# A change to a kernel

A Trainium2 kernel in raw Bass. Each change is traced through the code before it is run; then its result is given, and at the end why.

## The inputs

From the reference program:

~~~python
kernel_name = 'mk_early_fusion_embed_d1_tok_img768_r4_8785c7'
~~~

The reference program's inputs, by name, type and shape:

~~~text
x: float32 [64, 3, 224, 224]
x_txt: int32 [64, 77]
L0_tok_W: float32 [192, 768]
L0_tok_b: float32 [192]
L0_tok_class_token: float32 [192]
L0_tok_pos_emb: float32 [197, 192]
L0_txt_emb: float32 [8000, 192]
L0_txt_Wq: float32 [64, 192]
L0_txt_bq: float32 [192]
L0_txt_Wk: float32 [64, 192]
L0_txt_bk: float32 [192]
L0_txt_Wv: float32 [64, 192]
L0_txt_bv: float32 [192]
L0_txt_Wf: float32 [192, 192]
L0_txt_bf: float32 [192]
L0_txt_g1: float32 [192]
L0_txt_b1: float32 [192]
L0_txt_g2: float32 [192]
L0_txt_b2: float32 [192]
L0_attn_Wq: float32 [192, 256]
L0_attn_Wk: float32 [192, 256]
L0_attn_Wv: float32 [192, 256]
L0_attn_Wo: float32 [256, 192]
L0_attn_Wg: float32 [192, 192]
L0_ffn_ln_w: float32 [192]
L0_ffn_w_router: float32 [192, 16]
L0_ffn_wi: float32 [16, 192, 768]
L0_ffn_wo: float32 [16, 768, 192]
~~~

## The kernel

This version passes the check below. Parts that the changes do not touch are left out, as marked.

~~~python
from contextlib import ExitStack
import numpy as np
import concourse.bass as bass
from concourse import mybir
F32 = mybir.dt.float32
I32 = mybir.dt.int32
BF16 = mybir.dt.bfloat16
ALU = mybir.AluOpType
ACT = mybir.ActivationFunctionType
AX = mybir.AxisListType
ds = bass.ds
BATCH = 64
TXT = 77
IMG = 196
SEQ = 1 + IMG + TXT
D = 192
D0, D1 = 128, 64
# ... lines 18 to 20 left out
TH = 12
HD = D // TH
SLICE = D // 3
# ... lines 24 to 33 left out
NC_ = 3
PADT = C_OFF[2] + CH
KD = D // 96
AH, AD = 4, 64
DIM = AH * AD
AT0, AT1, AT2 = 0, SEQ, SEQ + (SEQ - C_OFF[1])
ATW = AT2 + C_LEN[2]
EXP = 16
CAP = 64
REGION = BATCH * CAP
TILE = 128
TILES = -(-BATCH * SEQ // TILE) + EXP
# ... lines 46 to 48 left out
F = 768
FC = F // 128
class Chain:
    def __init__(self, engine, sem):
        self.engine, self.sem, self.base, self.n = engine, sem, 0, 0
    def step(self, instruction):
        instruction.then_inc(self.sem, 1)
        self.n += 1
    def settle(self):
        self.engine.wait_ge(self.sem, self.base + self.n)
# ... lines 59 to 64 left out
class Scope:
    def __init__(self, nc, ctx, prefix):
        self.nc, self.ctx, self.prefix = nc, ctx, prefix
    def sb(self, name, shape, dt=F32):
        return self.ctx.enter_context(self.nc.sbuf_tensor(f"{self.prefix}_{name}", shape, dt))
    def ps(self, name, shape, dt=F32):
        return self.ctx.enter_context(self.nc.psum_tensor(f"{self.prefix}_{name}", shape, dt))
    def sem(self, name):
        return self.ctx.enter_context(self.nc.semaphore(f"{self.prefix}_{name}"))
def text_phase(nc, io, txt, ident, sems):
    with ExitStack() as ctx:
        S = Scope(nc, ctx, "t")
        S.sem = lambda name: sems.sem(f"t_{name}")
# ... lines 78 to 87 left out
        wv = S.sb("wv", [128, D])
        wf = S.sb("wf", [128, 2, D])
        vecs = S.sb("vecs", [128, 5, 2])
        hqk = S.sb("hqk", [128, 2, 2 * TXT])
        hv = S.sb("hv", [128, 2, 2 * TXT])
        q_sb = S.sb("q", [128, 2, 3, 2 * TXT])
        k_sb = S.sb("k", [128, 2, 3, 2 * TXT])
        v_sb = S.sb("v", [128, 4, 2 * D])
# ... lines 96 to 105 stand in the diff
        minus_half = S.sb("minus_half", [128, 2])
        shift = S.sb("shift", [128, 2])
        aff1 = S.sb("aff1", [128, 2, 2])
        aff2 = S.sb("aff2", [128, 2, 2])
        tb = S.sb("tb", [128, 2, 2, FCOL])
        ps_s = S.ps("scores", [128, 4, 512])
        ps_pt = S.ps("probsT", [128, 2, 512])
# ... lines 113 to 120 stand in the diff
        rows_turned, embedded, cleared = S.sem("rows_turned"), S.sem("embedded"), S.sem("cleared")
        aff1_ready, aff2_ready = S.sem("aff1_ready"), S.sem("aff2_ready")
        var_ready, rstd_ready = S.sem("var_ready"), S.sem("rstd_ready")
        base_low, base_high = S.sem("base_low"), S.sem("base_high")
        staged, projected, q_made, k_made = S.sem("staged"), S.sem("projected"), S.sem("q_made"), S.sem("k_made")
# ... lines 126 to 133 stand in the diff
        PAIRS = BATCH // 2
        def cols(b, n=1):
            return ds(b * TXT, n * TXT)
# ... lines 137 to 148 stand in the diff
        LOADS = 9
        @block.sync
        def _(sp):
            sp.dma_start(ids[:], io["ids"]).then_inc(loaded, 16)
            sp.dma_start(pos[:], io["pos"]).then_inc(loaded, 16)
            sp.dma_start(wqk[:], io["wqk"]).then_inc(loaded, 16)
            sp.dma_start(qk_bias[:], io["qk_bias"]).then_inc(loaded, 16)
# ... lines 156 to 161 stand in the diff
        def _(pool):
            pool.memset(minus_half[:], -0.5).then_inc(const_ready, 1)
            pool.wait_ge(const_ready, 1)
            pool.wait_ge(ids_ready, 1)
            with pool.Fori(0, BATCH // (2 * GATHERS)) as j:
                for par in range(2):
                    b = 2 * GATHERS * j + par * GATHERS
                    pool.wait_ge(rows_turned, b + GATHERS)
                    pool.tensor_copy(ids_now[:, par, :], ids_ok[:, ds(b, GATHERS)]).then_inc(ids_copied, 1)
                    pool.wait_ge(ids_copied, 2 * j + par + 1)
                    pool.sem_inc(passed_pool, 1)
                    for g in range(GATHERS):
                        pool.indirect_dma_start(
                            out=rows[:, par, g, :], out_offset=None, in_=io["emb"],
                            in_offset=bass.IndirectOffsetOnAxis(ap=ids_now[:, par, g:g + 1], axis=0),
                        ).then_inc(gathered[par], 16)
# ... lines 178 to 195 stand in the diff
                carry(pool, passed_pool)
                stage(0, 0)
                stage(2, 1)
                turns(pool, layer, turn)
                for k in range(2):
                    pool.wait_ge(var_ready, 2 * layer + k + 1)
                    pool.tensor_tensor(rstd[:], var_eps[:], minus_half[:], ALU.pow).then_inc(rstd_ready, 1)
# ... lines 203 to 209 stand in the diff
                    a = act.activation(q_sb[:, par, c, :], ps_q[:, 2 * c * TXT:2 * (c + 1) * TXT], ACT.Relu,
                                       bias=qk_bias[:, 0, c:c + 1], scale=float(D) ** -0.5)
                a.then_inc(q_made, 1)
            def k_relu(pair, par):
                act.wait_ge(projected, pair + 1)
                for c in range(3):
                    a = act.activation(k_sb[:, par, c, :], ps_k[:, 2 * c * TXT:2 * (c + 1) * TXT], ACT.Relu,
                                       bias=qk_bias[:, 1, c:c + 1])
                a.then_inc(k_made, 1)
            def v_relu(n, slot):
                act.wait_ge(v_projected, n + 2)
                for i in range(2):
# ... lines 222 to 240 stand in the diff
                act.activation(h[:, 0, :], h[:, 0, :], ACT.Identity, scale=aff2[:, 0, 0:1],
                               bias=aff2[:, 1, 0:1]).then_inc(base_low, 1)
                q_relu(pair0, 0)
                k_relu(pair0, 0)
                v_relu(n0, 0)
                turns(act, layer, turn)
                act.wait_ge(aff1_ready, layer + 1)
                with act.Fori(0, FSTEPS // 2) as j:
                    for par in range(2):
                        q = 2 * j + par
                        act.wait_ge(u_made, layer * FSTEPS + q + 1)
                        act.activation(tb[:, par, 0, :], h[:, 0, ds(q * FCOL, FCOL)], ACT.Identity,
                                       scale=aff1[:, 0, 0:1], bias=aff1[:, 1, 0:1])
                        act.activation(tb[0:D1, par, 1, :], h[0:D1, 1, ds(q * FCOL, FCOL)], ACT.Identity,
                                       scale=aff1[0:D1, 0, 1:2], bias=aff1[0:D1, 1, 1:2]).then_inc(t_ready, 1)
            act.wait_ge(aff2_ready, LAYERS + 1)
            with act.Fori(0, FSTEPS // 2) as j:
                for par in range(2):
                    q = 2 * j + par
                    act.wait_ge(y_stored, 4 * q + 4)
                    act.activation(tb[:, par, 0, :], h[:, 0, ds(q * FCOL, FCOL)], ACT.Identity,
                                   scale=aff2[:, 0, 0:1], bias=aff2[:, 1, 0:1])
                    act.activation(tb[0:D1, par, 1, :], h[0:D1, 1, ds(q * FCOL, FCOL)], ACT.Identity,
                                   scale=aff2[0:D1, 0, 1:2], bias=aff2[0:D1, 1, 1:2]).then_inc(y_ready, 1)
# ... lines 265 to 271 stand in the diff
                    pe.wait_ge(gathered[par], GATHERS * (16 * j + 16))
                    for g in range(GATHERS):
                        pe.wait_ge(embedded, 2 * GATHERS * j + par * GATHERS + g + 1)
                        pe.transpose(ps_s[:, g % 2, 0:TXT], rows[:, par, g, 0:D0], ident[0:TXT, 0:TXT])
                        pe.transpose(ps_s[0:D1, g % 2, TXT:2 * TXT], rows[:, par, g, D0:D], ident[0:TXT, 0:TXT]).then_inc(rows_turned, 1)
            def project(pair, par):
                pe.wait_ge(staged, pair + 1)
                for c in range(3):
                    t = slice(2 * c * TXT, 2 * (c + 1) * TXT)
                    pe.matmul(ps_q[:, t], wqk[0:SLICE, c, :], hqk[0:SLICE, par, :], start=True, stop=True)
                    mm = pe.matmul(ps_k[:, t], wqk[SLICE:128, c, :], hqk[SLICE:128, par, :], start=True, stop=True)
# ... lines 283 to 290 stand in the diff
                    for r in range(4):
                        g = slice(32 * r, 32 * r + 32)
                        mm = pe.matmul(ps_s[0:TXT, r, c * TXT:(c + 1) * TXT], q_sb[g, k // 2, c, t], k_sb[g, k // 2, c, t],
                                       start=True, stop=True)
                mm.then_inc(scored, 1)
            def turn_scores(par):
# ... lines 297 to 327 stand in the diff
                        pe.wait_ge(k_made, pair + 1)
                    if has(b, -1):
                        pe.wait_ge(lower_done, n)
                    scores(k)
# ... lines 332 to 339 stand in the diff
                    if has(b, -2):
                        pe.wait_ge(exp_done, n - 1)
                    turn_scores((k + 1) % 2)
# ... lines 343 to 349 stand in the diff
                if k % 2 == 1 and has(b, 1):
# ... lines 351 to 356 stand in the diff
                turns(pe, layer, turn)
                with pe.Fori(0, FSTEPS // 2) as j:
                    for par in range(2):
                        pe.wait_ge(t_ready, layer * FSTEPS + 2 * j + par + 1)
                        lo, hi = tb[:, par, 0, :], tb[:, par, 1, :]
                        pe.matmul(ps_s[:, par, 0:FCOL], wf[:, 0, 0:D0], lo, start=True, stop=False)
                        pe.matmul(ps_s[:, par, 0:FCOL], wf[:, 1, 0:D0], hi, start=False, stop=True)
                        pe.matmul(ps_s[0:D1, 2 + par, 0:FCOL], wf[:, 0, D0:D], lo, start=True, stop=False)
                        pe.matmul(ps_s[0:D1, 2 + par, 0:FCOL], wf[:, 1, D0:D], hi, start=False, stop=True).then_inc(f_ready, 1)
            with pe.Fori(0, FSTEPS // 2) as j:
                for par in range(2):
                    pe.wait_ge(y_ready, 2 * j + par + 1)
                    for k in range(4):
                        t = slice(k * TXT, (k + 1) * TXT)
                        pe.wait_ge(y_stored, 8 * j + 4 * par + k + 7)
                        pe.transpose(ps_s[0:TXT, k % 2, 0:D0], tb[:, par, 0, t], ident[:])
                        pe.transpose(ps_s[0:TXT, k % 2, D0:D], tb[0:D1, par, 1, t], ident[0:D1, 0:D1]).then_inc(y_turned, 1)
        @block.vector
        def _(dve):
# ... lines 376 to 381 stand in the diff
            dve.memset(one_cols[:, 1, HD:2 * HD], 1.0).then_inc(cleared, 1)
            dve.sem_inc(embedded, 2)
            dve.sem_inc(u_made, 2)
            dve.sem_inc(y_stored, 8)
            dve.wait_ge(loaded, 16 * LOADS)
            ch.step(dve.tensor_scalar(ids_low[:], ids[:], 0.0, float(VOCAB), ALU.is_lt, ALU.mult))
            ch.settle()
            ch.step(dve.tensor_tensor(ids_wrapped[:], ids[:], ids_low[:], ALU.add))
# ... lines 390 to 396 left out
            with dve.Fori(0, BATCH // 2) as j:
                for par in range(2):
                    b = 2 * j + par
                    dve.wait_ge(rows_turned, b + 2 * GATHERS + 1)
                    dve.scalar_tensor_tensor(out=h[:, 0, cols(b)], in0=ps_s[:, par, 0:TXT], scalar=2.0,
                                             in1=pos[:, 0, :], op0=ALU.mult, op1=ALU.add)
                    dve.scalar_tensor_tensor(out=h[0:D1, 1, cols(b)], in0=ps_s[0:D1, par, TXT:2 * TXT], scalar=2.0,
                                             in1=pos[0:D1, 1, :], op0=ALU.mult, op1=ALU.add).then_inc(embedded, 1)
            dve.wait_ge(embedded, BATCH + 2)
            dve.sem_inc(aff2_ready, 1)
            wide = [TXT, 4, 3, TXT]
            def lower(n, par):
                s = ps_s[0:TXT, :, 0:SC].rearrange("p r (c t) -> p r c t", c=3)
                dve.wait_ge(scored, n + 1)
                dve.tensor_reduce(out=top[:, par, :, :], in_=s, axis=AX.X, op=ALU.max).then_inc(topped, 1)
# ... lines 412 to 438 stand in the diff
                ch.settle()
                dve.tensor_scalar(var_eps[:], mv[:, :, 1], BN_EPS, None, ALU.add).then_inc(var_ready, 1)
                dve.wait_ge(rstd_ready, n)
                ch.step(dve.tensor_tensor(aff[:, 0, :], vecs[:, which, :], rstd[:], ALU.mult))
                ch.settle()
                ch.step(dve.tensor_tensor(shift[:], mv[:, :, 0], aff[:, 0, :], ALU.mult))
                ch.settle()
                dve.tensor_tensor(aff[:, 1, :], vecs[:, which + 1, :], shift[:], ALU.subtract).then_inc(ready, 1)
            for layer in range(LAYERS):
                dve.wait_ge(aff2_ready, layer + 1)
# ... lines 449 to 457 stand in the diff
                        dve.wait_ge(f_ready, layer * FSTEPS + q + 1)
                        dve.scalar_tensor_tensor(out=h[:, 0, ds(q * FCOL, FCOL)], in0=ps_s[:, par, 0:FCOL], scalar=vecs[:, 0, 0:1],
                                                 in1=tb[:, par, 0, :], op0=ALU.add, op1=ALU.add)
                        dve.scalar_tensor_tensor(out=h[0:D1, 1, ds(q * FCOL, FCOL)], in0=ps_s[0:D1, 2 + par, 0:FCOL],
                                                 scalar=vecs[0:D1, 0, 1:2], in1=tb[0:D1, par, 1, :], op0=ALU.add,
                                                 op1=ALU.add).then_inc(u_made, 1)
                        dve.wait_ge(u_made, layer * FSTEPS + q + 3)
                        dve.bn_stats(out=stats[:, 0, ds(q, 1), :], in_=h[:, 0, ds(q * FCOL, FCOL)])
                        dve.bn_stats(out=stats[0:D1, 1, ds(q, 1), :], in_=h[0:D1, 1, ds(q * FCOL, FCOL)]).then_inc(u_ready, 1)
                dve.wait_ge(u_ready, (layer + 1) * FSTEPS)
                dve.sem_inc(passed_dve, 1)
                affine(aff2, FSTEPS, 3, 2 * layer + 2, aff2_ready)
            with dve.Fori(0, BATCH // 2) as j:
                for par in range(2):
                    b = 2 * j + par
                    dve.wait_ge(y_turned, b + 1)
                    dve.tensor_copy(txt[:, ds(b, 1), :], ps_s[0:TXT, par, 0:D]).then_inc(y_stored, 1)
def carry(engine, sem):
    engine.sem_inc(sem, 1)
def fusion_phase(nc, io, out, txt, ident, rows_dram, table_dram, run, sems):
    with ExitStack() as ctx:
        S = Scope(nc, ctx, "f")
        S.sem = lambda name: sems.sem(f"f_{name}")
# ... lines 481 to 486 left out
        wv = S.sb("wv", [128, KD, DIM])
# ... lines 488 to 512 left out
        at = S.sb("at", [128, AH, ATW])
# ... lines 514 to 529 left out
        slot = S.sb("slot", [CH, 2, NC_], I32)
        ob = S.sb("ob", [CH, 2, NC_, D])
        B = [S.ps(f"bank{n}", [128, 512]) for n in range(8)]
        loaded, made, filled = S.sem("loaded"), S.sem("made"), S.sem("filled")
        xk_in = [S.sem("xk_in0"), S.sem("xk_in1")]
        rows_out = [S.sem("rows_out0"), S.sem("rows_out1")]
        slots_out = [S.sem("slots_out0"), S.sem("slots_out1")]
        (tok_done, h_ready, text_ready, var1, rstd1, ln1, xT_turned, xT_lo, xT_hi, qk_done, qk_read, fm,
         vg_done, vg_ready, at_done, masked, num_done, o_ready, oT_turned, oT_ready, oT_high, y_done, h2_ready,
         var2, rstd2, rms_ready, l_ready, normed, base_ready, nT_turned, nT_ready, lg_done, ex_in, ex_ready,
         rp_ready, hot_ready, cum_done, slots_ready, ob_ready, pool_chain, chain, passed_dve, passed_pool) = (S.sem(n) for n in (
# ... lines 541 to 555 left out
        passed_sp = S.sem("passed_sp")
# ... lines 557 to 559 left out
        def _(sp):
            sp.dma_start(wt[:], io["w_tok"]).then_inc(loaded, 16)
            sp.dma_start(posb[:], io["pos_emb"]).then_inc(loaded, 16)
            sp.dma_start(bias[:], io["tok_bias"]).then_inc(loaded, 16)
            for t, n in ((wq, "a_wq"), (wk, "a_wk"), (wv, "a_wv"), (wg, "a_wg")):
                sp.dma_start(t[:], io[n]).then_inc(loaded, 16)
            sp.dma_start(wo[:], io["a_wo"].rearrange("(k p) n -> p k n", p=128)).then_inc(loaded, 16)
            sp.dma_start(wr[:], io["w_router"]).then_inc(loaded, 16)
            sp.dma_start(lnw[:], io["ln_w"].partition_broadcast(CH)).then_inc(loaded, 16)
            sp.dma_start(mask[:], io["mask"]).then_inc(loaded, 16)
            sp.dma_start(rank[:], io["rank"]).then_inc(loaded, 16)
            sp.wait_ge(made, MADE)
            sp.dma_start(table_dram.rearrange("(p n) o -> p (n o)", p=128), pad_ids[:]).then_inc(filled, 16)
            def load_patches(b, p2):
                sp.wait_ge(tok_done, b + 1)
                carry(sp, passed_sp)
                sp.dma_start(xk[:, p2, :, :].rearrange("p k t -> p (k t)"),
                             io["patches"][ds(b, 1), :, :].rearrange("b p n -> (b p) n")).then_inc(xk_in[p2], 16)
# ... lines 578 to 600 left out
        def _(pool):
# ... lines 602 to 614 left out
            def turn(i, p4, a, b1, b2, c, d):
                p2 = p4 % 2
                if c:
                    pool.wait_ge(var2, i - 2)
                    pool.tensor_tensor(rs2[:], ve2[:], minus_half[:], ALU.pow).then_inc(rstd2, 1)
                    pool.wait_ge(rstd2, i - 2)
                    ch.step(pool.tensor_tensor(ms1[:], mv2[:, :, 1], rs2[:], ALU.mult))
                    ch.settle()
                    ch.step(pool.tensor_tensor(ms2[:], ms1[:], rs2[:], ALU.mult))
                    ch.settle()
                    carry(pool, passed_pool)
                    ch.step(pool.tensor_scalar(ms3[:], ms2[:], 1e-6, None, ALU.add))
                    ch.settle()
                    pool.tensor_tensor(rms[:], ms3[:], minus_half[:], ALU.pow).then_inc(rms_ready, 1)
                if a:
                    pool.wait_ge(var1, i + 1)
                    pool.tensor_tensor(rs1[:], ve1[:], minus_half[:], ALU.pow).then_inc(rstd1, 1)
                if c:
                    q = 1 - p2
                    pool.wait_ge(normed, i - 2)
                    pool.tensor_tensor(rt[:, q, :, D:2 * D], h[:, (p4 + 1) % 4, :, :], ln2[:], ALU.add).then_inc(base_ready, 1)
                if d:
                    pool.wait_ge(slots_ready, i - 2)
                    carry(pool, passed_pool)
                    for n in range(NC_):
                        rows = slice(0, C_LEN[n])
                        pool.indirect_dma_start(
                            out=table_dram, out_offset=bass.IndirectOffsetOnAxis(ap=slot[rows, p2, n:n + 1], axis=0),
                            in_=tid_i[rows, p2, n:n + 1], in_offset=None,
                            bounds_check=EXP * REGION - 1, oob_is_err=False).then_inc(slots_out[p2], 16)
                if c:
                    q = 1 - p2
                    pool.wait_ge(rp_ready, i - 2)
                    carry(pool, passed_pool)
                    for n in range(NC_):
                        mm = pool.tensor_scalar(ob[:, q, n, :], rt[:, q, n, 0:D], rt[:, q, n, 2 * D:2 * D + 1], None, ALU.mult)
                    ch.step(mm)
                    ch.settle()
                    pool.tensor_tensor(ob[:, q, :, :], ob[:, q, :, :], rt[:, q, :, D:2 * D], ALU.add).then_inc(ob_ready, 1)
# ... lines 654 to 668 left out
        def _(act):
            act.wait_ge(made, MADE)
            def turn(i, p4, a, b1, b2, c, d):
                p2 = p4 % 2
                if a:
                    if not isinstance(i, int) or i >= 4:
                        act.wait_ge(l_ready, i - 3)
                        act.wait_ge(base_ready, i - 3)
                    act.activation(h[0:TXT, p4, 2, :], txt[:, ds(i, 1), :].rearrange("p b n -> p (b n)"), ACT.Copy).then_inc(text_ready, 1)
                if b1:
                    q = 1 - p2
                    for n in range(4):
                        act.wait_ge(qk_done, 4 * (i - 1) + n + 1)
                        act.wait_ge(fm, 4 * (i - 1) + n + 1)
                        act.activation(e_sb[:, n, :], B[3 + n][:, 0:SEQ], ACT.Exp)
                        act.activation(r_sb[:, n, :], B[3 + n][:, 0:SEQ], ACT.Relu).then_inc(qk_read, 1)
                if c:
                    act.wait_ge(nT_turned, i - 2)
                    act.activation(nT[0:96, 0, 0:SEQ], B[1][0:96, 0:SEQ], ACT.Copy)
                    act.activation(nT[0:96, 1, 0:SEQ], B[2][0:96, 0:SEQ], ACT.Copy).then_inc(nT_ready, 1)
                if b1:
                    act.wait_ge(vg_done, 4 * (i - 1) + 1)
                    act.activation(va[0:CH, q, 0:2, :, 0:AD], B[3][0:CH, :].rearrange("p (c h e) -> p c h e", c=2, h=AH), ACT.Copy).then_inc(vg_ready, 1)
                    act.wait_ge(vg_done, 4 * (i - 1) + 2)
                    act.activation(va[0:CH, q, 2, :, 0:AD], B[4][0:CH, 0:DIM].rearrange("p (h e) -> p h e", h=AH), ACT.Copy).then_inc(vg_ready, 1)
                    act.wait_ge(vg_done, 4 * (i - 1) + 3)
                    act.activation(th[:, q, 0:2, :], B[5][0:CH, 0:2 * D].rearrange("p (c n) -> p c n", c=2), ACT.Tanh, scale=0.5).then_inc(vg_ready, 1)
                    act.wait_ge(vg_done, 4 * (i - 1) + 4)
                    act.activation(th[:, q, 2, :], B[6][0:CH, 0:D], ACT.Tanh, scale=0.5).then_inc(vg_ready, 1)
                if a:
                    act.wait_ge(xT_turned, i + 1)
                    act.activation(xT[0:96, p2, 0, 0:SEQ], B[1][0:96, 0:SEQ], ACT.Copy).then_inc(xT_lo, 1)
                if b2:
                    act.wait_ge(oT_turned, i - 1)
                    act.activation(oT[:, 0, 0:SEQ], B[1][:, 0:SEQ], ACT.Copy).then_inc(oT_ready, 1)
                if c:
                    act.wait_ge(ex_in, i - 2)
                    act.activation(ex[:], less[:], ACT.Exp).then_inc(ex_ready, 1)
            turns(act, turn)
        @block.tensor
        def _(pe):
# ... lines 710 to 797 left out
            def turn(i, p4, a, b1, b2, c, d):
# ... lines 799 to 858 left out
        def _(dve):
# ... lines 860 to 873 left out
            def turn(i, p4, a, b1, b2, c, d):
# ... lines 875 to 877 left out
                def masks(first):
                    for n in range(first, first + 4):
# ... lines 880 to 882 left out
                        dve.tensor_tensor(at[0:CH, hh, lo:hi], B[3 + n % 4][0:CH, 0:hi - lo], mask[:, lo:hi], ALU.mult).then_inc(masked, 1)
                if c:
# ... lines 885 to 894 left out
                    dve.tensor_scalar(ve2[:], mv2[:, :, 1], LN_EPS, None, ALU.add).then_inc(var2, 1)
                if a:
# ... lines 897 to 899 left out
                    dve.tensor_tensor(h[:, p4, 0:2, :], B[0][0:CH, 0:2 * D].rearrange("p (c n) -> p c n", c=2), posb[:],
                                      ALU.add).then_inc(h_ready, 1)
# ... lines 902 to 912 left out
                    dve.tensor_scalar(ve1[:], mv1[:, :, 1], LN_EPS, None, ALU.add).then_inc(var1, 1)
# ... lines 914 to 920 left out
                if b1:
                    for n in range(4):
                        dve.wait_ge(qk_read, 4 * (i - 1) + n + 1)
                        dve.scalar_tensor_tensor(out=qk[:, q2, n, 0:SEQ], in0=e_sb[:, n, :], scalar=1.0, in1=r_sb[:, n, :],
                                                 op0=ALU.min, op1=ALU.add).then_inc(fm, 1)
                if b2:
                    masks(0)
                if c:
                    dve.wait_ge(l_ready, i - 2)
                    dve.wait_ge(rms_ready, i - 2)
                    if not isinstance(i, int) or i >= 5:
                        dve.wait_ge(rows_out[q2], 48 * (i - 3 - (1 - p2)) if not isinstance(i, int) else 96 * ((i - 3) // 2))
# ... lines 933 to 938 left out
                if d:
# ... lines 940 to 954 left out
                    if not isinstance(i, int) or i >= 6:
                        dve.wait_ge(slots_out[p2], 24 * (i - 4 - p2) if not isinstance(i, int) else 48 * ((i - 4) // 2))
                    dve.tensor_copy(tid_i[:, p2, :], tid[:])
                    dve.tensor_tensor(slot[:, p2, :], slot0[:], over[:], ALU.add).then_inc(slots_ready, 1)
# ... lines 959 to 982 left out
                if c:
# ... lines 984 to 999 left out
                    dve.reciprocal(rt[:, q2, :, 2 * D:2 * D + 1].rearrange("p c o -> p (c o)"), esum[:]).then_inc(rp_ready, 1)
                if b2:
# ... lines 1002 to 1007 left out
                    dve.scalar_tensor_tensor(out=h[:, (p4 + 2) % 4, :, :], in0=gated[:], scalar=0.5, in1=h[:, (p4 + 2) % 4, :, :],
                                             op0=ALU.mult, op1=ALU.add).then_inc(h2_ready, 1)
# ... lines 1010 to 1022 left out
def moe_phase(nc, io, out, ident, rows_dram, table_dram, run, sems):
    with ExitStack() as ctx:
        S = Scope(nc, ctx, "m")
        S.sem = lambda name: sems.sem(f"m_{name}")
# ... lines 1027 to 1038 left out
        expert_i, offs_i = S.sb("expert_i", [1, TILES], I32), S.sb("offs_i", [1, TILES], I32)
        offs = S.sb("offs", [1, TILES])
        NB = 9
        AHEAD = 5
        NW = 3
        idt = S.sb("ids", [TILE, NB], I32)
        g = S.sb("rows", [TILE, NB, ROW])
        wi = S.sb("wi", [128, NW, F + F // 2])
# ... lines 1047 to 1055 left out
        loaded, small, made, tiles_ready = S.sem("loaded"), S.sem("small"), S.sem("made"), S.sem("tiles_ready")
        ids_in = [S.sem(f"ids_in{n}") for n in range(NB)]
        rows_in = [S.sem(f"rows_in{n}") for n in range(NB)]
        rows_out = [S.sem(f"rows_out{n}") for n in range(NB)]
        w_in = [S.sem(f"w_in{n}") for n in range(NW)]
        (x_turned, xa_ready, xr_ready, up_done, hT_lo, hT_hi, y_done, finished, chain, passed_sp, passed_pool) = (S.sem(n) for n in (
# ... lines 1062 to 1066 left out
        def _(sp):
            sp.dma_start(below[:], io["below"]).then_inc(small, 16)
            sp.dma_start(tnum[:], io["tnum"]).then_inc(small, 16)
            sp.dma_start(rank[:], io["rank"][0:1, 0, :]).then_inc(small, 16)
            sp.dma_start(wo[:], io["wo"]).then_inc(loaded, 16)
            sp.wait_ge(tiles_ready, 1)
            def load_ids(t, p, before):
                off = sp.value_load(offs_i[0:1, ds(t, 1)], min_val=0, max_val=EXP * REGION)
                if before is not None:
# ... lines 1076 to 1101 stand in the diff
        @block.gpsimd
        def _(pool):
            pool.memset(g[:], 0.0).then_inc(made, 1)
            pool.wait_ge(made, 1)
            def gather(t, j, p):
                pool.wait_ge(ids_in[p], 16 * j + 16)
                if not isinstance(t, int) or t >= NB:
                    pool.wait_ge(finished, t - NB + 1)
                carry(pool, passed_pool)
# ... lines 1111 to 1128 left out
            with pool.Fori(1, GRP - 1) as j:
                nine(j)
            for p in range(NB):
                t = NB * (GRP - 1) + p
                if t + AHEAD < TILES:
                    gather(t + AHEAD, GRP - 1, p + AHEAD)
                scatter(t, p)
            for p in range(NB):
# ... lines 1137 to 1157 stand in the diff
            pe.wait_ge(loaded, 16)
            pe.wait_ge(tiles_ready, 1)
            def turn_x(t, j, p):
                pe.wait_ge(rows_in[p], 16 * j + 16)
                pe.transpose(ps_x[0][:, 0:TILE], g[:, p, 0:D0], ident[:])
                pe.transpose(ps_x[1][0:D1, 0:TILE], g[:, p, D0:D], ident[:]).then_inc(x_turned, 1)
            def up(t, j, w, seen):
                pe.wait_ge(w_in[w], 16 * seen)
# ... lines 1166 to 1179 left out
                mm.then_inc(up_done, 1)
# ... lines 1181 to 1190 left out
            def cycle(t, j, k):
                up(t + 1, j, (k + 1) % NW, 6 * j + (k + 1) // NW + 1)
                turn_x(t + 2, 2 * j + (k + 2) // NB, (k + 2) % NB)
                down(t, k % 2)
# ... lines 1195 to 1209 left out
        def _(dve):
# ... lines 1211 to 1242 left out
            dve.sem_inc(tiles_ready, 1)
            dve.wait_ge(made, 1)
            def relu(t, par):
                dve.wait_ge(up_done, t + 1)
                dve.tensor_scalar(hidT[:, par, HC:FC, :], ps_u[1][:, 0:FH].rearrange("p (f t) -> p f t", f=HC), 0.0, None,
                                  ALU.max).then_inc(hT_hi, 1)
            def x_copy(t):
                dve.wait_ge(x_turned, t + 1)
                dve.tensor_copy(xr[0:D1, :], ps_x[1][0:D1, 0:TILE])
                dve.tensor_copy(xr[D1:128, :], ps_x[1][0:D1, 0:TILE]).then_inc(xr_ready, 1)
            def finish(t, p, before):
# ... lines 1254 to 1256 left out
                dve.scalar_tensor_tensor(out=ob[:, p, :], in0=ps_y[:, 0:D], scalar=g[:, p, 2 * D:2 * D + 1], in1=g[:, p, D:2 * D],
                                         op0=ALU.mult, op1=ALU.add).then_inc(finished, 1)
# ... lines 1259 to 1261 left out
            def cycle(t, k, before):
                relu(t + 1, 1 - k % 2)
                x_copy(t + 2)
                finish(t, k % NB, before)
# ... lines 1266 to 1276 left out
def build(nc, io, out):
    with ExitStack() as ctx:
        S = Scope(nc, ctx, "g")
        rows_dram = nc.dram_tensor("token_rows", [BATCH * SEQ, ROW], F32, kind="Internal").ap()
        table_dram = nc.dram_tensor("expert_table", [TABLE, 1], I32, kind="Internal").ap()
        ident = S.sb("ident", [128, 128])
        run = S.sb("run", [CH, EXP])
        made = S.sem("made")
        with nc.Block() as block:
            @block.gpsimd
            def _(pool):
                pool.memset(ident[:], 0.0).then_inc(made, 1)
# ... lines 1289 to 1297 left out
def layout(inputs):
# ... lines 1299 to 1352 left out
    wi, wo = a["L0_ffn_wi"], a["L0_ffn_wo"]
# ... lines 1354 to 1357 left out
def kernel(**inputs):
# ... lines 1359 to 1362 left out
    io = {k: nc.dram_tensor(f"in_{k}", v.shape, mybir.dt.from_np(v.dtype), kind="ExternalInput").ap()
# ... lines 1364 to 1368 left out
~~~

## The check

Each version is built for the chip and then run in the instruction-level simulator with its race detector on. The run must end, and the outputs must be finite and agree with the reference within bounds. A version can fail by a data race, a semaphore race, a deadlock, NaN or inf, wrong values, a read of memory that it has not written, or a refusal by the build. The simulator fills memory that was never written with NaN and refuses most reads of bytes that still belong to an earlier tile.

## Change 1, to the kernel above

~~~diff
--- before.py
+++ after.py
@@ -96,10 +96,11 @@
         one_cols = S.sb("one_cols", [128, 2, 32])
         top = S.sb("top", [TXT, 2, 4, 3])
         lowered = S.sb("lowered", [TXT, 2, 4, 3, TXT])
-        pt = S.sb("pt", [TXT, 2, TH, TXT])
-        inv = S.sb("inv", [128, 2 * TXT])
-        o_sb = S.sb("o", [128, 2, 2, TXT])
-        stats = S.sb("stats", [128, 2, BATCH, 6])
+        pt = S.sb("pt", [128, 4, TH, TXT])
+        inv = S.sb("inv", [128, 3, TXT])
+        o_sb = S.sb("o", [128, 3, TXT])
+        share = S.sb("share", [128, 4, TXT])
+        stats = S.sb("stats", [128, 2, BATCH // 4, 6])
         mv = S.sb("mv", [128, 2, 2])
         var_eps = S.sb("var_eps", [128, 2])
         rstd = S.sb("rstd", [128, 2])
@@ -113,8 +114,8 @@
         ps_q = S.ps("q_bank", [128, 512])
         ps_k = S.ps("k_bank", [128, 512])
         SC = 3 * TXT
-        o_ps = ps_k[:, 0:2 * TXT]
-        d_ps = ps_k[:, 2 * TXT:4 * TXT]
+        o_ps = ps_k[:, 0:SC].rearrange("p (s t) -> p s t", s=3)
+        d_ps = ps_k[:, SC:2 * SC].rearrange("p (s t) -> p s t", s=3)
         loaded, const_ready = S.sem("loaded"), S.sem("const_ready")
         ids_ready, ids_copied = S.sem("ids_ready"), S.sem("ids_copied")
         gathered = [S.sem("gathered0"), S.sem("gathered1")]
@@ -126,8 +127,8 @@
         v_projected, v_made = S.sem("v_projected"), S.sem("v_made")
         scored, topped, lower_done, turned, exp_done = (S.sem("scored"), S.sem("topped"), S.sem("lower_done"), S.sem("turned"),
                                                         S.sem("exp_done"))
-        mixed, inverted, divided, added, z_ready = (S.sem("mixed"), S.sem("inverted"), S.sem("divided"), S.sem("added"),
-                                                    S.sem("z_ready"))
+        mixed, inverted, o_out, shared, shifted = (S.sem("mixed"), S.sem("inverted"), S.sem("o_out"), S.sem("shared"), S.sem("shifted"))
+        added, z_ready = S.sem("added"), S.sem("z_ready")
         t_ready, f_ready, u_made, u_ready = S.sem("t_ready"), S.sem("f_ready"), S.sem("u_made"), S.sem("u_ready")
         y_ready, y_turned, y_stored = S.sem("y_ready"), S.sem("y_turned"), S.sem("y_stored")
         dve_chain, passed_dve, passed_pool = S.sem("dve_chain"), S.sem("passed_dve"), S.sem("passed_pool")
@@ -137,12 +138,12 @@
         def turns(engine, layer, turn):
             n0, pair0 = layer * BATCH, layer * PAIRS
             for b in range(4):
-                turn(b, n0 + b, pair0 + b // 2, b)
+                turn(b, n0 + b, pair0 + b // 2, b, 0)
             with engine.Fori(0, BATCH // 4 - 2) as j:
                 for k in range(4):
-                    turn(4 * j + 4 + k, 4 * j + (n0 + 4 + k), 2 * j + (pair0 + 2 + k // 2), k)
+                    turn(4 * j + 4 + k, 4 * j + (n0 + 4 + k), 2 * j + (pair0 + 2 + k // 2), k, j + 1)
             for b in range(BATCH - 4, BATCH + 3):
-                turn(b, n0 + b, pair0 + b // 2, b % 4)
+                turn(b, n0 + b, pair0 + b // 2, b % 4, b // 4)
         def has(b, ahead):
             return not isinstance(b, int) or 0 <= b + ahead < BATCH
         block = ctx.enter_context(nc.Block())
@@ -156,6 +157,7 @@
             sp.dma_start(wv[:], io["wv"]).then_inc(loaded, 16)
             sp.dma_start(wf[:], io["Wf"]).then_inc(loaded, 16)
             sp.dma_start(vecs[:], io["vecs"]).then_inc(loaded, 16)
+            sp.wait_ge(cleared, 2)
             for par in range(2):
                 sp.dma_start(hv[SLICE:SLICE + 1, par, :], io["ones"]).then_inc(loaded, 16)
         @block.gpsimd
@@ -178,18 +180,31 @@
             def stage(b, par):
                 pool.tensor_copy(hqk[:, par, :], h[:, 0, cols(b, 2)])
                 pool.tensor_copy(hv[0:SLICE, par, :], h[0:D1, 1, cols(b, 2)]).then_inc(staged, 1)
-            def turn(b, n, pair, k):
+            def turn(b, n, pair, k, quad):
                 if k % 2 == 1 and has(b, 3):
                     pool.wait_ge(projected, pair + 1)
                     pool.wait_ge(v_projected, n + 1)
                     carry(pool, passed_pool)
                     stage(b + 3, k // 2)
                 if has(b, -2):
-                    pool.wait_ge(divided, n - 1)
+                    add(b - 2, n - 2, pair, k % 2)
+            def add(b, n, pair, par):
+                pool.wait_ge(inverted, n + 1)
+                pool.wait_ge(o_out, n + 1)
+                carry(pool, passed_pool)
+                if par:
+                    pool.tensor_tensor(share[0:D1, 2, :], o_sb[0:D1, 2, :], inv[0:D1, 2, :], ALU.mult)
+                pool.tensor_tensor(share[:, par, :], o_sb[:, par, :], inv[:, par, :], ALU.mult).then_inc(shared, 1)
+                pool.wait_ge(shared, n + 1)
+                if par:
                     carry(pool, passed_pool)
-                    c = cols(b - 2)
-                    pool.tensor_tensor(h[:, 0, c], h[:, 0, c], o_sb[:, k % 2, 0, :], ALU.add)
-                    pool.tensor_tensor(h[0:D1, 1, c], h[0:D1, 1, c], o_sb[0:D1, k % 2, 1, :], ALU.add).then_inc(added, 1)
+                    pool.tensor_tensor(share[0:D1, 3, :], o_sb[D1:128, 2, :], inv[D1:128, 2, :], ALU.mult).then_inc(shifted, 1)
+                    pool.wait_ge(shifted, pair)
+                carry(pool, passed_pool)
+                if par:
+                    pool.tensor_tensor(h[0:D1, 1, cols(b - 1)], h[0:D1, 1, cols(b - 1)], share[0:D1, 2, :], ALU.add)
+                    pool.tensor_tensor(h[0:D1, 1, cols(b)], h[0:D1, 1, cols(b)], share[0:D1, 3, :], ALU.add)
+                pool.tensor_tensor(h[:, 0, cols(b)], h[:, 0, cols(b)], share[:, par, :], ALU.add).then_inc(added, 1)
             for layer in range(LAYERS):
                 pool.wait_ge(base_low, layer + 1)
                 pool.wait_ge(base_high, layer + 1)
@@ -203,7 +218,7 @@
         @block.scalar
         def _(act):
             act.wait_ge(loaded, 16 * LOADS)
-            act.wait_ge(cleared, 3)
+            act.wait_ge(cleared, 4)
             def q_relu(pair, par):
                 act.wait_ge(projected, pair + 1)
                 for c in range(3):
@@ -222,19 +237,26 @@
                     v4 = ps_q[0:TXT, i * D:(i + 1) * D].rearrange("p (g two d) -> p g two d", two=2, d=HD)
                     to = v_sb[0:TXT, slot + i, :].rearrange("p (g q d) -> p g q d", q=4, d=HD)[:, :, 0:4:3, :]
                     act.activation(to, v4, ACT.Relu).then_inc(v_made, 1)
-            def exp(n, par):
+            def exp(n, slot):
                 act.wait_ge(turned, n + 1)
-                act.activation(pt[:, par, :, :].rearrange("p (f g) t -> p f (g t)", f=2), ps_pt[0:TXT, :, 0:2 * SC],
+                act.activation(pt[0:TXT, slot, :, :].rearrange("p (f g) t -> p f (g t)", f=2), ps_pt[0:TXT, :, 0:2 * SC],
                                ACT.Exp).then_inc(exp_done, 1)
-            def turn(b, n, pair, k):
+            def take_o(n, par):
+                act.wait_ge(inverted, n + 1)
+                if not isinstance(n, int) or n >= 2:
+                    act.wait_ge(added, n - 1)
+                act.activation(o_sb[:, par:1 + 2 * par, :], o_ps[:, par:1 + 2 * par, :], ACT.Copy).then_inc(o_out, 1)
+            def turn(b, n, pair, k, quad):
                 if k % 2 == 0 and has(b, 2):
                     k_relu(pair + 1, 1 - k // 2)
                 if has(b, -1):
-                    exp(n - 1, (k + 1) % 2)
+                    exp(n - 1, (k + 3) % 4)
                 if k % 2 == 0 and has(b, 2):
                     q_relu(pair + 1, 1 - k // 2)
                 if k % 2 == 1 and has(b, 1):
                     v_relu(n + 1, (k + 1) % 4)
+                if has(b, -2):
+                    take_o(n - 2, k % 2)
             for layer in range(LAYERS):
                 n0, pair0 = layer * BATCH, layer * PAIRS
                 act.wait_ge(aff2_ready, layer + 1)
@@ -265,7 +287,7 @@
         @block.tensor
         def _(pe):
             pe.wait_ge(loaded, 16 * LOADS)
-            pe.wait_ge(cleared, 3)
+            pe.wait_ge(cleared, 4)
             pe.sem_inc(rows_turned, 2 * GATHERS)
             with pe.Fori(0, BATCH // (2 * GATHERS)) as j:
                 for par in range(2):
@@ -283,8 +305,11 @@
                 mm.then_inc(projected, 1)
             def project_v(par):
                 for i in range(2):
-                    pe.matmul(ps_q[0:TXT, i * D:(i + 1) * D], hv[0:SLICE + 1, par, i * TXT:(i + 1) * TXT], wv[0:SLICE + 1, :],
+                    pe.matmul(ps_q[0:TXT, i * D:(i + 1) * D], hv[:, par, i * TXT:(i + 1) * TXT], wv[:],
                               start=True, stop=True).then_inc(v_projected, 1)
+            def keep_busy(n):
+                for _ in range(n):
+                    pe.matmul(ps_pt[:, 0, 0:2 * D], ident[:], wf[:].rearrange("p c d -> p (c d)"), start=True, stop=True)
             def scores(k):
                 t = slice((k % 2) * TXT, (k % 2 + 1) * TXT)
                 for c in range(3):
@@ -297,31 +322,22 @@
                 for c in range(3):
                     for r in range(4):
                         head = 4 * c + r
-                        mm = pe.transpose(ps_pt[0:TXT, head // 6, (head % 6) * TXT:(head % 6 + 1) * TXT], lowered[:, par, r, c, :],
+                        mm = pe.transpose(ps_pt[0:TXT, head // 6, (head % 6) * TXT:(head % 6 + 1) * TXT], lowered[0:TXT, par, r, c, :],
                                           ident[0:TXT, 0:TXT])
                 mm.then_inc(turned, 1)
             def mix(k):
-                par = k % 2
-                for i in range(2):
-                    for g in range(4):
-                        at = slice(32 * g, 32 * g + 32)
-                        pe.matmul(o_ps[at, 0:TXT], v_sb[0:TXT, k, 32 * (2 * g + i):32 * (2 * g + i) + 32], pt[:, par, 2 * g + i, :],
-                                  start=(i == 0), stop=(i == 1))
-                for i in range(2):
-                    for g in range(4):
-                        at = slice(32 * g, 32 * g + 32)
-                        pe.matmul(d_ps[at, 0:TXT], one_cols[0:TXT, i, :], pt[:, par, 2 * g + i, :], start=(i == 0), stop=(i == 1))
-                for i in range(2):
-                    for g in (4, 5):
-                        at = slice(32 * (g - 2), 32 * (g - 2) + 32)
-                        pe.matmul(o_ps[at, TXT:2 * TXT], v_sb[0:TXT, k, 32 * (2 * g + i):32 * (2 * g + i) + 32], pt[:, par, 2 * g + i, :],
-                                  start=(i == 0), stop=(i == 1))
-                for i in range(2):
-                    for g in (4, 5):
-                        at = slice(32 * (g - 2), 32 * (g - 2) + 32)
-                        mm = pe.matmul(d_ps[at, TXT:2 * TXT], one_cols[0:TXT, i, :], pt[:, par, 2 * g + i, :], start=(i == 0), stop=(i == 1))
+                def pairs(slot, which):
+                    for out in (o_ps, d_ps):
+                        for i in range(2):
+                            for q, (b4, g) in enumerate(which):
+                                left = v_sb[:, b4, 32 * (2 * g + i):32 * (2 * g + i) + 32] if out is o_ps else one_cols[:, i, :]
+                                mm = pe.matmul(out[32 * q:32 * q + 32, slot, :], left, pt[:, b4, 2 * g + i, :], start=(i == 0), stop=(i == 1))
+                    return mm
+                mm = pairs(k % 2, [(k, g) for g in range(4)])
+                if k % 2:
+                    mm = pairs(2, [(b4, g) for b4 in (k - 1, k) for g in (4, 5)])
                 mm.then_inc(mixed, 1)
-            def turn(b, n, pair, k):
+            def turn(b, n, pair, k, quad):
                 if has(b, 0):
                     if k % 2 == 0:
                         pe.wait_ge(q_made, pair + 1)
@@ -332,8 +348,11 @@
                 if k % 2 == 0 and has(b, 2):
                     pe.wait_ge(v_made, 2 * pair + 2)
                     if has(b, -3):
-                        pe.wait_ge(divided, n - 2)
+                        pe.wait_ge(inverted, n - 2)
+                        pe.wait_ge(o_out, n - 2)
                     project(pair + 1, 1 - k // 2)
+                    if not has(b, -1):
+                        keep_busy(4)
                 if has(b, -1):
                     if not has(b, 0):
                         pe.wait_ge(lower_done, n)
@@ -343,7 +362,8 @@
                 if has(b, -2):
                     pe.wait_ge(exp_done, n - 1)
                     if has(b, -3):
-                        pe.wait_ge(divided, n - 2)
+                        pe.wait_ge(inverted, n - 2)
+                        pe.wait_ge(o_out, n - 2)
                     if k % 2 == 0 and has(b, 2):
                         pe.wait_ge(k_made, pair + 2)
                     mix((k + 2) % 4)
@@ -351,6 +371,8 @@
                     pe.wait_ge(q_made, pair + 2)
                     project_v(1 - k // 2)
             for layer in range(LAYERS):
+                pe.wait_ge(aff2_ready, layer + 1)
+                keep_busy(6)
                 project(layer * PAIRS, 0)
                 pe.wait_ge(q_made, layer * PAIRS + 1)
                 project_v(0)
@@ -376,6 +398,8 @@
             ch = Chain(dve, dve_chain)
             ch.step(dve.memset(one_cols[:], 0.0))
             dve.memset(v_sb[:], 0.0).then_inc(cleared, 1)
+            dve.memset(hv[D1:128, :, :], 0.0)
+            dve.memset(pt[:], 0.0).then_inc(cleared, 1)
             dve.memset(tb[:], 0.0).then_inc(cleared, 1)
             ch.settle()
             dve.memset(one_cols[:, 0, 0:HD], 1.0)
@@ -412,27 +436,22 @@
                 dve.wait_ge(topped, n + 1)
                 dve.tensor_tensor(lowered[:, par, :, :, :], s, top[:, par, :, :].unsqueeze(3).to_broadcast(wide),
                                   ALU.subtract).then_inc(lower_done, 1)
-            def divide(n, par, used):
+            def invert(n, par):
                 dve.wait_ge(mixed, n + 1)
-                dve.reciprocal(inv[:, 0:TXT], d_ps[:, 0:TXT])
-                dve.reciprocal(inv[D1:128, TXT:2 * TXT], d_ps[D1:128, TXT:2 * TXT]).then_inc(inverted, 1)
-                dve.wait_ge(inverted, n + 1)
-                if used is not None:
-                    dve.wait_ge(added, used)
-                dve.tensor_tensor(o_sb[:, par, 0, :], o_ps[:, 0:TXT], inv[:, 0:TXT], ALU.mult)
-                dve.tensor_tensor(o_sb[0:D1, par, 1, :], o_ps[D1:128, TXT:2 * TXT], inv[D1:128, TXT:2 * TXT],
-                                  ALU.mult).then_inc(divided, 1)
-            def measure(b, n):
+                if not isinstance(n, int) or n >= 2:
+                    dve.wait_ge(added, n - 1)
+                dve.reciprocal(inv[:, par:1 + 2 * par, :], d_ps[:, par:1 + 2 * par, :]).then_inc(inverted, 1)
+            def measure(quad, n):
                 dve.wait_ge(added, n + 1)
-                dve.bn_stats(out=stats[:, 0, ds(b, 1), :], in_=h[:, 0, cols(b)])
-                dve.bn_stats(out=stats[0:D1, 1, ds(b, 1), :], in_=h[0:D1, 1, cols(b)]).then_inc(z_ready, 1)
-            def turn(b, n, pair, k):
+                dve.bn_stats(out=stats[:, 0, ds(quad, 1), :], in_=h[:, 0, cols(4 * quad, 4)])
+                dve.bn_stats(out=stats[0:D1, 1, ds(quad, 1), :], in_=h[0:D1, 1, cols(4 * quad, 4)]).then_inc(z_ready, 1)
+            def turn(b, n, pair, k, quad):
                 if has(b, 0):
                     lower(n, k % 2)
                 if has(b, -2):
-                    divide(n - 2, k % 2, n - 3 if has(b, -4) else None)
-                if has(b, -3):
-                    measure(b - 3, n - 3)
+                    invert(n - 2, k % 2)
+                if k == 2 and has(b, -6):
+                    measure(quad - 1, n - 3)
             def affine(aff, count, which, n, ready):
                 dve.bn_aggr(out=mv[:, 0, :], in_=stats[:, 0, 0:count, :].rearrange("p n s -> p (n s)"))
                 ch.step(dve.bn_aggr(out=mv[0:D1, 1, :], in_=stats[0:D1, 1, 0:count, :].rearrange("p n s -> p (n s)")))
@@ -449,9 +468,9 @@
                 dve.tensor_scalar(h[0:D1, 1, :], h[0:D1, 1, :], aff2[0:D1, 0, 1:2], aff2[0:D1, 1, 1:2],
                                   ALU.mult, ALU.add).then_inc(base_high, 1)
                 turns(dve, layer, turn)
-                dve.wait_ge(z_ready, (layer + 1) * BATCH)
+                dve.wait_ge(z_ready, (layer + 1) * (BATCH // 4))
                 dve.sem_inc(passed_dve, 1)
-                affine(aff1, BATCH, 1, 2 * layer + 1, aff1_ready)
+                affine(aff1, BATCH // 4, 1, 2 * layer + 1, aff1_ready)
                 with dve.Fori(0, FSTEPS // 2) as j:
                     for par in range(2):
                         q = 2 * j + par
@@ -1076,26 +1095,17 @@
                     sp.wait_ge(rows_out[p], 16 * before)
                     carry(sp, passed_sp)
                 sp.dma_start(idt[:, p:p + 1], table_dram[ds(off, TILE), :]).then_inc(ids_in[p], 16)
-            def load_up(t, w):
-                e = sp.value_load(expert_i[0:1, ds(t, 1)], min_val=0, max_val=EXP - 1)
-                if not isinstance(t, int) or t >= NW:
-                    sp.wait_ge(up_done, t - NW + 1)
-                    carry(sp, passed_sp)
-                sp.dma_start(wi[:, w, :], io["wi"][ds(e, 1), :, :].rearrange("e p f -> (e p) f")).then_inc(w_in[w], 16)
             for p in range(AHEAD + 1):
                 load_ids(p, p, None)
             for p in range(NB):
-                load_up(p, p % NW)
                 q = p + AHEAD + 1
                 load_ids(q, q % NB, 1 if q >= NB else None)
             with sp.Fori(1, GRP - 1) as j:
                 for p in range(NB):
-                    load_up(NB * j + p, p % NW)
                     q = p + AHEAD + 1
                     load_ids(NB * j + q, q % NB, j + q // NB)
             for p in range(NB):
                 t = NB * (GRP - 1) + p
-                load_up(t, p % NW)
                 if t + AHEAD + 1 < TILES:
                     q = p + AHEAD + 1
                     load_ids(t + AHEAD + 1, q % NB, GRP - 1 + q // NB)
@@ -1137,21 +1147,34 @@
                 pool.wait_ge(rows_out[p], 16 * GRP)
         @block.scalar
         def _(act):
+            act.wait_ge(tiles_ready, 1)
+            def load_up(t, w):
+                e = act.value_load(expert_i[0:1, ds(t, 1)], min_val=0, max_val=EXP - 1)
+                act.dma_start(wi[:, w, :], io["wi"][ds(e, 1), :, :].rearrange("e p f -> (e p) f")).then_inc(w_in[w], 16)
             def relu(t, par):
                 act.wait_ge(up_done, t + 1)
                 act.activation(hidT[:, par, 0:HC, :], ps_u[0][:, 0:FH].rearrange("p (f t) -> p f t", f=HC), ACT.Relu).then_inc(hT_lo, 1)
             def x_copy(t):
                 act.wait_ge(x_turned, t + 1)
                 act.activation(xa[:], ps_x[0][:, 0:TILE], ACT.Copy).then_inc(xa_ready, 1)
+            for w in range(NW):
+                load_up(w, w)
             x_copy(0)
             relu(0, 0)
+            load_up(NW, 0)
             x_copy(1)
-            with act.Fori(0, (TILES - 3) // 2) as j:
-                for k in range(2):
-                    relu(2 * j + k + 1, 1 - k)
-                    x_copy(2 * j + k + 2)
-            relu(TILES - 2, 1)
-            x_copy(TILES - 1)
+            def cycle(t, k):
+                relu(t + 1, (k + 1) % 2)
+                load_up(t + 1 + NW, (k + 1) % NW)
+                x_copy(t + 2)
+            with act.Fori(0, (TILES - 3) // 6 - 1) as j:
+                for k in range(6):
+                    cycle(6 * j + k, k)
+            for t in range(TILES - 9, TILES - 2):
+                relu(t + 1, (t + 1) % 2)
+                if t + 1 + NW < TILES:
+                    load_up(t + 1 + NW, (t + 1) % NW)
+                x_copy(t + 2)
             relu(TILES - 1, 0)
         @block.tensor
         def _(pe):
~~~

### Trace

1. Inventory, in order.
- Buffers: `pt` grows to 128 partitions and 4 slots, `inv` and `o_sb` become 3 slots, `share` is new, `stats` shrinks to 16 columns.
- `o_ps`/`d_ps` become `[128, 3, 77]` views of `ps_k`. Semaphores `o_out`, `shared`, `shifted` replace `divided`.
- `turns` passes `quad`. SP waits `cleared >= 2` before the `ones` DMAs.
- Pool gets `add`, ACT gets `take_o`, and `exp` uses 4 slots.
- PE gets K=128 `project_v`, `keep_busy`, the paired `mix` and an `aff2_ready` wait.
- DVE gets two memsets, `invert` and quad `measure`.
- In the MoE phase, `load_up` moves from SP to ACT, whose loop is unrolled by 6.

2. Startup. DVE increments `cleared` at the `v_sb`, `pt`, `tb` and `one_cols` memsets: 1, 2, 3, 4. Value 2 also covers `dve.memset(hv[D1:128, :, :], 0.0)`, issued just before on the in-order DVE queue. Could the memset erase the ones row 64? SP waits for 2 first. Could SP and DVE block each other? All four increments precede `dve.wait_ge(loaded, 16 * LOADS)`. Loads: 7 plus 2 equals 9. No cycle.

3. Rows that K=128 now reads. `hv`: 0..63 staged, 64 ones, 65..127 zero; `wv[:]` is loaded whole. `v_sb` and `pt` rows 77..127 are zero, since ACT writes only `0:TXT`. `one_cols` is cleared on all partitions. PE and ACT wait for `cleared >= 4`. No unwritten byte enters a contraction.

4. `keep_busy` writes `ps_pt[:, 0, 0:384]` from `ident` and `wf`, both full. Can ACT's `exp` still be reading that bank? It runs at layer start, after `aff2_ready >= layer + 1`, which follows the whole previous layer, and at b=0, where `has(b, -1)` is false and no exp of this layer exists. The later transposes overwrite it. `aff2_ready` is 1 from DVE's `sem_inc` for layer 0, so PE is not stuck.

5. `mix` flags. Per quadrant q the order is o with i=0 (start), o with i=1, then d with i=0 (start), d with i=1. The Trainium skill's PSUM page says a first matmul clears bits over the bank and its quadrants, not data. No group is open in that quadrant when d starts, so o's finished sums stand. An odd image then runs slot 2: quadrants 0,1 take image k-1 groups 4,5 and quadrants 2,3 take image k. All 128 partitions of slots 0, 1 and 2 are written before a reader takes them, and each denominator is a sum of exponentials.

6. Buffer reuse in `mix`. Image b-2 is mixed at turn b. At b=5 (k=1) it is image 3, reading v slots 2 and 3. ACT's `v_relu` at that turn writes slots 2 and 3 for images 6, 7. Does it overtake? It needs `v_projected >= n + 3`, given by `project_v` issued after `mix` in the same PE turn, and matmuls complete in program order. Closed. `pt`: exp of image 4 into slot 0 at turn 5 waits `turned >= 5`, from transposes issued after mixes 0 and 1 (turns 2 and 3). Closed.

7. Bank `ps_k`. DVE reads `d_ps`, then `take_o` waits `inverted >= n+1` before reading `o_ps`, so the two readers never overlap. PE's next mix or project waits both `inverted` and `o_out` at n-2, which is image n-3 complete. On even turns mix also waits `k_made >= pair + 2`, so `k_relu` has finished. At b=2 the `has(b, -3)` waits are skipped; no mix of this layer has happened and the last layer is drained.

8. `inv`, `o_sb`, `share`. In `inv` and `o_sb`, image n uses slot 0, or slots 1 and 2 if odd. Writers DVE and ACT wait `added >= n - 1`, meaning image n-2 was added. Layer 0 images 0 and 1 skip it, having no predecessor. Pool writes `share` after `o_out >= n+1`, which carries the same `added` wait, so old `share` readers are done.

9. Pool across cores. `share[0:D1, 3, :] <- o_sb[D1:128, 2, :]` has both inputs at partition 64 and output at 0, all in SBUF. The Trainium skill's GPSIMD page warns that consecutive Pool instructions are no barrier between cores. Is there a wait before the read? `pool.wait_ge(shifted, pair)`: turn 3 adds image 1 with pair 1, and the increment count is 1; at turn 65 pair is pair0+32 and the count is equal. `share` slots 0..2 are covered by `shared`. No printed rule refuses the differing output start partition; the page does not state its legality for Pool, a small residue.

10. Progress, turn b. PE scores, projects (needs ACT's `take_o(n-3)` from turn b-1), turns scores, mixes. ACT's `k_relu` precedes `take_o(n-2)`, so the even-turn `k_made` wait is met. At odd turns `v_relu` needs `project_v`, which needs `q_made` from turn b-1. DVE's `invert(n-2)` needs Pool's add of n-4, a turn b-2 item. No cycle.

11. `measure`. At b=6, quad 1: slot 0, wait `added >= n-2`, that is 4 at layer 0. The loop has b=4j+6 with slot j. At b=66, `66 // 4 - 1` is 15 and `has(66, -6)` holds. That is 16 increments per layer, matching `BATCH // 4`. Each covers 308 columns. Odd adds include the high half of both images, so all four images are complete. If `FCOL` is 4*77, as the final loop's slices suggest, FSTEPS is 16 and fits `stats`.

12. Space. Growth is 7392+308-308+1232-2304 = 6320 bytes per partition. The large printed ones (`h` near 39 KB, `txt` 49 KB, `pt` near 15 KB) stay far from the limit. Two extra semaphores; the total is not printed.

13. MoE. TILES is 137+16=153. The loop `(150)//6 - 1` = 24 trips covers t=0..143, the tail 144..150, then `relu(152, 0)`. Relus 0..152 and x copies 0..152 each occur once. Loads: 0,1,2, then 3, then t+4 up to 152, with slot (t+1)%3 equal to (t+4)%3.

14. Is `wi` overwritten early? `load_up(t+4)` follows `relu(t+1)`, whose `act.wait_ge(up_done, t + 2)` covers the last read of that slot. The DMA has no `carry` before it, unlike SP's version; the wait is still a separate earlier instruction on ACT's own stream. Does anything in `carry` add needed ordering? Its increments are not seen waited on in printed lines. PE's previous wait on `w_in[w]` precedes the next DMA on that semaphore, so counts do not mix. `expert_i` is guarded by `tiles_ready >= 1`.

15. SP without `load_up`. `load_ids` for q >= 9 keeps `rows_out[p] >= 16 * before`, which implies gather and scatter of that slot are over. No other SP access leaned on `up_done`.

16. Weighing: no printed line yields a fault. The riskiest accesses are ACT's weight DMA into `wi`, closed by the `up_done` wait in `relu`, and Pool's partition-shifting multiply, closed by `shifted`. The forecast is a pass, with leftover doubt on the missing `carry` and that Pool operand form.

Verdict before the run: it passes the check (chance of passing: 82 in 100).

### Result

The version passed the check. It also gave the right result on a Trainium2 chip.

## Why change 1 passed

A near version failed with a data race:

~~~text
RaceCondition: Serialization hazard (Pool instruction with Q7 core 4 reading SBUF partitions 64-79 then Pool instruction with Q7 core 0 reading SBUF partitions 64-79): the earlier instruction is Pool instruction #98 and engine Pool is only synchronized with Pool instructions through #96 when the current instruction issues; two Q7 cores both reading, or both writing, the same 16 SBUF partitions at the same time can corrupt data and hang the Pool engine (seen on trn2 hardware). Make the Pool engine wait for the earlier instruction's completion before it issues the current one.
Earlier instruction:
[cut]
~~~

From that version to this one:

~~~diff
--- before.py
+++ after.py
@@ -100,5 +100,5 @@
         inv = S.sb("inv", [128, 3, TXT])
         o_sb = S.sb("o", [128, 3, TXT])
-        share = S.sb("share", [128, 3, TXT])
+        share = S.sb("share", [128, 4, TXT])
         stats = S.sb("stats", [128, 2, BATCH // 4, 6])
         mv = S.sb("mv", [128, 2, 2])
@@ -128,6 +128,6 @@
         scored, topped, lower_done, turned, exp_done = (S.sem("scored"), S.sem("topped"), S.sem("lower_done"), S.sem("turned"),
                                                         S.sem("exp_done"))
-        mixed, inverted, o_out, shared, added, z_ready = (S.sem("mixed"), S.sem("inverted"), S.sem("o_out"), S.sem("shared"),
-                                                          S.sem("added"), S.sem("z_ready"))
+        mixed, inverted, o_out, shared, shifted = (S.sem("mixed"), S.sem("inverted"), S.sem("o_out"), S.sem("shared"), S.sem("shifted"))
+        added, z_ready = S.sem("added"), S.sem("z_ready")
         t_ready, f_ready, u_made, u_ready = S.sem("t_ready"), S.sem("f_ready"), S.sem("u_made"), S.sem("u_ready")
         y_ready, y_turned, y_stored = S.sem("y_ready"), S.sem("y_turned"), S.sem("y_stored")
@@ -188,19 +188,22 @@
                     stage(b + 3, k // 2)
                 if has(b, -2):
-                    add(b - 2, n - 2, k % 2)
-            def add(b, n, par):
+                    add(b - 2, n - 2, pair, k % 2)
+            def add(b, n, pair, par):
                 pool.wait_ge(inverted, n + 1)
                 pool.wait_ge(o_out, n + 1)
                 carry(pool, passed_pool)
                 if par:
-                    pool.tensor_tensor(share[0:D1, 1, :], o_sb[0:D1, 2, :], inv[0:D1, 2, :], ALU.mult)
-                    pool.tensor_tensor(share[0:D1, 2, :], o_sb[D1:128, 2, :], inv[D1:128, 2, :], ALU.mult)
-                pool.tensor_tensor(share[:, 0, :], o_sb[:, par, :], inv[:, par, :], ALU.mult).then_inc(shared, 1)
+                    pool.tensor_tensor(share[0:D1, 2, :], o_sb[0:D1, 2, :], inv[0:D1, 2, :], ALU.mult)
+                pool.tensor_tensor(share[:, par, :], o_sb[:, par, :], inv[:, par, :], ALU.mult).then_inc(shared, 1)
                 pool.wait_ge(shared, n + 1)
+                if par:
+                    carry(pool, passed_pool)
+                    pool.tensor_tensor(share[0:D1, 3, :], o_sb[D1:128, 2, :], inv[D1:128, 2, :], ALU.mult).then_inc(shifted, 1)
+                    pool.wait_ge(shifted, pair)
                 carry(pool, passed_pool)
                 if par:
-                    pool.tensor_tensor(h[0:D1, 1, cols(b - 1)], h[0:D1, 1, cols(b - 1)], share[0:D1, 1, :], ALU.add)
-                    pool.tensor_tensor(h[0:D1, 1, cols(b)], h[0:D1, 1, cols(b)], share[0:D1, 2, :], ALU.add)
-                pool.tensor_tensor(h[:, 0, cols(b)], h[:, 0, cols(b)], share[:, 0, :], ALU.add).then_inc(added, 1)
+                    pool.tensor_tensor(h[0:D1, 1, cols(b - 1)], h[0:D1, 1, cols(b - 1)], share[0:D1, 2, :], ALU.add)
+                    pool.tensor_tensor(h[0:D1, 1, cols(b)], h[0:D1, 1, cols(b)], share[0:D1, 3, :], ALU.add)
+                pool.tensor_tensor(h[:, 0, cols(b)], h[:, 0, cols(b)], share[:, par, :], ALU.add).then_inc(added, 1)
             for layer in range(LAYERS):
                 pool.wait_ge(base_low, layer + 1)
~~~

The shifted multiply is the fragile place: `pool.tensor_tensor(share[0:D1, 3, :], o_sb[D1:128, 2, :], inv[D1:128, 2, :], ALU.mult)`. The message supplies the deciding rule: two Q7 cores must not both read, or both write, the same 16 SBUF partitions at once, and Pool must wait for the earlier instruction's completion. Cores are counted from the operand's start partition, so here core 0 reads partitions 64-79. In a 128-partition instruction, core 4 reads them.

The near version issued its shifted multiply right after the 64-partition one, with no Pool wait on recent 128-partition work. Its message reports core 4 and then core 0, synchronized only through #96 while the earlier instruction is #98. That earlier instruction is likely the `hqk` copy in `stage` or the previous image's `h[:, 0, cols(b)]` add; the message does not name the line.

The 128-partition multiply, which carried `shared` in both versions, now comes before the shifted multiply, and `pool.wait_ge(shared, n + 1)` stands between them. On the other side, `pool.wait_ge(shifted, pair)` holds back the 128-partition add into `h`, where core 4 reads 64-79 again. The count is exact: turn 3 gives 1 and turn 65 of layer 0 gives 32. The low and shifted products had separate slots in both versions; the fourth `share` slot gives each image parity its own full-width slot.

The trace in hindsight. The forecast was right. Step 9 came nearest: it picked the shifted multiply and checked the `shifted` count. It treated that wait only as protection for reading the product, and never asked which cores read partitions 64-79 beforehand, so `pool.wait_ge(shared, n + 1)` was not credited with closing the overlap. The recounts hold: 6320 bytes, 153 tiles, 24 loop trips, 16 measures per layer. The result settles step 9's doubt about the differing output start partition, and step 14's and step 16's about the missing `carry`, in the simulator and in the chip run. Steps 11 (`FCOL`), 14 (`carry` counts) and 15 (what `rows_out` implies) leaned partly on left-out lines.

To carry over. When a Pool instruction's SBUF operand starts at a partition other than 0, count its cores from that start and check for a completion wait or an explicit drain between it and each Pool instruction, before and after, neighbouring or not, in which a different core touches the same 16 partitions in the same way (both reading, or both writing). A wait that protects only the product does not cover this.
